# Set-up order, softmax-sum timing and VectorE main-loop order reworked in the fused attention and MoE kernel

A Trainium2 kernel in raw Bass, reviewed for correctness before it was run.

## The reference

~~~python
import numpy as np
import jax
import jax.numpy as jnp
def _softmax(x, axis=-1):
    return jax.nn.softmax(x, axis=axis)
def _gelu(x):
    return jax.nn.gelu(x, approximate=True)
def _silu(x):
    return jax.nn.silu(x)
def _sigmoid(x):
    return jax.nn.sigmoid(x)
def _layernorm(x, axis=-1, eps=1e-05):
    m = jnp.mean(x, axis=axis, keepdims=True)
    v = jnp.var(x, axis=axis, keepdims=True)
    return (x - m) / jnp.sqrt(v + eps)
def _scatter_add(tgt, idx, src, axis=0):
    return tgt.at[idx].add(src)
def _segment_sum(src, seg, n):
    return jax.ops.segment_sum(src, seg, n)
kernel_name = 'mk_prb_d1_jaxref_r8_9b9305'
def setup_inputs(seed: int=0):
    np.random.seed(seed)
    _w = jnp.asarray
    def _L0_attn_setup():
        import jax, jax.numpy as jnp
        import numpy as np
        ROPE_THETA = 10000.0
        def rope(t, rot_dim):
            S = t.shape[-2]
            half = rot_dim // 2
            inv_freq = 1.0 / ROPE_THETA ** (jnp.arange(0, rot_dim, 2, dtype=jnp.float32) / rot_dim)
            freqs = jnp.arange(S, dtype=jnp.float32)[:, None] * inv_freq[None, :]
            freqs = jnp.repeat(freqs, 2, axis=-1)
            cos, sin = (jnp.cos(freqs), jnp.sin(freqs))
            t_rot, t_pass = (t[..., :rot_dim], t[..., rot_dim:])
            x = t_rot.reshape(*t_rot.shape[:-1], half, 2)
            rh = jnp.stack([-x[..., 1], x[..., 0]], axis=-1).reshape(t_rot.shape)
            t_rot = t_rot * cos + rh * sin
            return jnp.concatenate([t_rot, t_pass], axis=-1)
        def feature_map(x):
            norm = jnp.sqrt(jnp.sum(x * x, axis=-1, keepdims=True))
            return x / jnp.maximum(norm, 1e-12)
        key = jax.random.key(seed)
        kx, kwi, kwo = jax.random.split(key, 3)
        B, S, D = (8, 512, 256)
        scale = 0.02
        return {'X': jax.random.normal(kx, (B, S, D), dtype=jnp.float32), 'W_in': jax.random.normal(kwi, (3 * D, D), dtype=jnp.float32) * scale, 'b_in': jnp.zeros((3 * D,), dtype=jnp.float32), 'W_out': jax.random.normal(kwo, (D, D), dtype=jnp.float32) * scale, 'b_out': jnp.zeros((D,), dtype=jnp.float32)}
    _L0_attn_in = _L0_attn_setup()
    def _L0_ffn_setup():
        import jax, jax.numpy as jnp
        import numpy as np
        E = 64
        K = 6
        CAP = 64
        SCALE = 1.0
        H = 256
        I = 96
        SI = I * 2
        B, S = (2, 128)
        def _moe(x, gate_w, gate_up_proj, down_proj, shared_gate_w, shared_up_w, shared_down_w):
            b, s, h = x.shape
            T = b * s
            xf = x.reshape(T, h)
            scores = jax.nn.softmax(xf @ gate_w.T, axis=-1)
            topk_w, topk_idx = jax.lax.top_k(scores, K)
            topk_w = topk_w * SCALE
            flat_e = topk_idx.reshape(-1)
            order = jnp.argsort(flat_e)
            sorted_e = flat_e[order]
            sorted_tok = (order // K).astype(jnp.int32)
            sorted_w = topk_w.reshape(-1)[order]
            counts = jnp.zeros((E,), jnp.int32).at[flat_e].add(1)
            offsets = jnp.cumsum(counts) - counts
            pos = jnp.arange(T * K, dtype=jnp.int32) - offsets[sorted_e]
            buf_tok = jnp.full((E, CAP), T, jnp.int32).at[sorted_e, pos].set(sorted_tok, mode='drop')
            buf_w = jnp.zeros((E, CAP), x.dtype).at[sorted_e, pos].set(sorted_w, mode='drop')
            xp = jnp.concatenate([xf, jnp.zeros((1, h), x.dtype)], axis=0)
            gx = xp[buf_tok]
            gu = jnp.einsum('ech,ehi->eci', gx, gate_up_proj)
            g, u = jnp.split(gu, 2, axis=-1)
            hid = jax.nn.silu(g) * u
            eo = jnp.einsum('eci,eih->ech', hid, down_proj) * buf_w[..., None]
            routed = jnp.zeros((T + 1, h), x.dtype).at[buf_tok.reshape(-1)].add(eo.reshape(-1, h))[:T]
            shared = jax.nn.silu(xf @ shared_gate_w.T) * (xf @ shared_up_w.T) @ shared_down_w.T
            return (routed + shared).reshape(b, s, h)
        key = jax.random.key(seed)
        ks = jax.random.split(key, 7)
        x = jax.random.normal(ks[0], (B, S, H), jnp.float32)
        gate_w = jax.random.normal(ks[1], (E, H), jnp.float32) * 0.02
        gate_up_proj = jax.random.normal(ks[2], (E, H, 2 * I), jnp.float32) * 0.02
        down_proj = jax.random.normal(ks[3], (E, I, H), jnp.float32) * 0.02
        shared_gate_w = jax.random.normal(ks[4], (SI, H), jnp.float32) * 0.02
        shared_up_w = jax.random.normal(ks[5], (SI, H), jnp.float32) * 0.02
        shared_down_w = jax.random.normal(ks[6], (H, SI), jnp.float32) * 0.02
        return dict(x=x, gate_w=gate_w, gate_up_proj=gate_up_proj, down_proj=down_proj, shared_gate_w=shared_gate_w, shared_up_w=shared_up_w, shared_down_w=shared_down_w)
    _L0_ffn_in = _L0_ffn_setup()
    _d = {'L0_attn_X': _L0_attn_in['X'], 'L0_attn_W_in': _L0_attn_in['W_in'], 'L0_attn_b_in': _L0_attn_in['b_in'], 'L0_attn_W_out': _L0_attn_in['W_out'], 'L0_attn_b_out': _L0_attn_in['b_out'], 'L0_ffn_gate_w': _L0_ffn_in['gate_w'], 'L0_ffn_gate_up_proj': _L0_ffn_in['gate_up_proj'], 'L0_ffn_down_proj': _L0_ffn_in['down_proj'], 'L0_ffn_shared_gate_w': _L0_ffn_in['shared_gate_w'], 'L0_ffn_shared_up_w': _L0_ffn_in['shared_up_w'], 'L0_ffn_shared_down_w': _L0_ffn_in['shared_down_w']}
    _x0 = _d['L0_attn_X']
    _d['L0_attn_X'] = jax.random.normal(jax.random.fold_in(jax.random.key(seed), 1), (2, 1024, 256), dtype=_x0.dtype)
    del _x0
    return _d
def reference(L0_attn_X, L0_attn_W_in, L0_attn_b_in, L0_attn_W_out, L0_attn_b_out, L0_ffn_gate_w, L0_ffn_gate_up_proj, L0_ffn_down_proj, L0_ffn_shared_gate_w, L0_ffn_shared_up_w, L0_ffn_shared_down_w):
    def _L0_attn_ref(X, W_in, b_in, W_out, b_out):
        import jax, jax.numpy as jnp
        import numpy as np
        ROPE_THETA = 10000.0
        def rope(t, rot_dim):
            S = t.shape[-2]
            half = rot_dim // 2
            inv_freq = 1.0 / ROPE_THETA ** (jnp.arange(0, rot_dim, 2, dtype=jnp.float32) / rot_dim)
            freqs = jnp.arange(S, dtype=jnp.float32)[:, None] * inv_freq[None, :]
            freqs = jnp.repeat(freqs, 2, axis=-1)
            cos, sin = (jnp.cos(freqs), jnp.sin(freqs))
            t_rot, t_pass = (t[..., :rot_dim], t[..., rot_dim:])
            x = t_rot.reshape(*t_rot.shape[:-1], half, 2)
            rh = jnp.stack([-x[..., 1], x[..., 0]], axis=-1).reshape(t_rot.shape)
            t_rot = t_rot * cos + rh * sin
            return jnp.concatenate([t_rot, t_pass], axis=-1)
        def feature_map(x):
            norm = jnp.sqrt(jnp.sum(x * x, axis=-1, keepdims=True))
            return x / jnp.maximum(norm, 1e-12)
        D = X.shape[-1]
        QKV = jnp.einsum('bsd,ed->bse', X, W_in) + b_in
        Q, K, V = jnp.split(QKV, 3, axis=-1)
        rot_dim = D // 2
        Q = rope(Q, rot_dim)
        K = rope(K, rot_dim)
        A = jnp.sum(feature_map(K) * V, axis=-2)
        Y = A[:, None, :] * Q
        Y = jnp.einsum('bsd,ed->bse', Y, W_out) + b_out
        return Y + X
    def _L0_ffn_ref(x, gate_w, gate_up_proj, down_proj, shared_gate_w, shared_up_w, shared_down_w):
        import jax, jax.numpy as jnp
        import numpy as np
        E = 64
        K = 6
        CAP = 64
        SCALE = 1.0
        H = 256
        I = 96
        SI = I * 2
        B, S = (2, 128)
        def _moe(x, gate_w, gate_up_proj, down_proj, shared_gate_w, shared_up_w, shared_down_w):
            b, s, h = x.shape
            T = b * s
            xf = x.reshape(T, h)
            scores = jax.nn.softmax(xf @ gate_w.T, axis=-1)
            topk_w, topk_idx = jax.lax.top_k(scores, K)
            topk_w = topk_w * SCALE
            flat_e = topk_idx.reshape(-1)
            order = jnp.argsort(flat_e)
            sorted_e = flat_e[order]
            sorted_tok = (order // K).astype(jnp.int32)
            sorted_w = topk_w.reshape(-1)[order]
            counts = jnp.zeros((E,), jnp.int32).at[flat_e].add(1)
            offsets = jnp.cumsum(counts) - counts
            pos = jnp.arange(T * K, dtype=jnp.int32) - offsets[sorted_e]
            buf_tok = jnp.full((E, CAP), T, jnp.int32).at[sorted_e, pos].set(sorted_tok, mode='drop')
            buf_w = jnp.zeros((E, CAP), x.dtype).at[sorted_e, pos].set(sorted_w, mode='drop')
            xp = jnp.concatenate([xf, jnp.zeros((1, h), x.dtype)], axis=0)
            gx = xp[buf_tok]
            gu = jnp.einsum('ech,ehi->eci', gx, gate_up_proj)
            g, u = jnp.split(gu, 2, axis=-1)
            hid = jax.nn.silu(g) * u
            eo = jnp.einsum('eci,eih->ech', hid, down_proj) * buf_w[..., None]
            routed = jnp.zeros((T + 1, h), x.dtype).at[buf_tok.reshape(-1)].add(eo.reshape(-1, h))[:T]
            shared = jax.nn.silu(xf @ shared_gate_w.T) * (xf @ shared_up_w.T) @ shared_down_w.T
            return (routed + shared).reshape(b, s, h)
        return _moe(x, gate_w, gate_up_proj, down_proj, shared_gate_w, shared_up_w, shared_down_w)
    x = L0_attn_X
    xn = _layernorm(x, axis=-1)
    x = x + _L0_attn_ref(xn, L0_attn_W_in, L0_attn_b_in, L0_attn_W_out, L0_attn_b_out) + _L0_ffn_ref(xn, L0_ffn_gate_w, L0_ffn_gate_up_proj, L0_ffn_down_proj, L0_ffn_shared_gate_w, L0_ffn_shared_up_w, L0_ffn_shared_down_w)
    return x
_drawn_inputs = setup_inputs
def setup_inputs(seed=0):
    import zlib
    import numpy as np
    out = dict(_drawn_inputs(seed))
    spreads = {'L0_attn_b_in': (0.0, 0.423), 'L0_attn_b_out': (0.0, 0.8)}
    factors = {'L0_ffn_gate_w': 8.0,
     'L0_ffn_gate_up_proj': 8.0,
     'L0_ffn_down_proj': 8.0,
     'L0_ffn_shared_gate_w': 7.853,
     'L0_ffn_shared_up_w': 7.729,
     'L0_ffn_shared_down_w': 7.739}
    for name, (base, spread) in spreads.items():
        noise = np.random.default_rng([zlib.crc32(name.encode()), seed]).standard_normal(out[name].shape)
        drawn = base * np.exp(spread * noise) if base else spread * noise
        out[name] = jnp.asarray(drawn.astype(out[name].dtype))
    for name, factor in factors.items():
        out[name] = (out[name] * factor).astype(out[name].dtype)
    return out
~~~

## The kernel before

This version passed the check below.

Parts that the change does not touch are left out, as marked.

~~~python
from contextlib import ExitStack
import concourse.bass as bass
from concourse import mybir
F32 = mybir.dt.float32
F32R = mybir.dt.float32r
U32 = mybir.dt.uint32
I32 = mybir.dt.int32
ALU = mybir.AluOpType
ACT = mybir.ActivationFunctionType
AX_X = mybir.AxisListType.X
P = 128
D = 256
KD = D // P
T = 2048
NT = T // P
NG = 4
TG = NT // NG
GT = TG * P
SEQ_TILES = NT // 2
ROT = D // 2
E = 64
TOPK = 6
CAP = 64
I = 96
SI = 2 * I
NP = E // 2
NW = 3
ROW = D + E
SUMROWS = T + CAP
QKV = 3 * D
SH0 = QKV
WCOLS = SH0 + 2 * SI
EPS = 1e-5
LOWEST = -87.3
PADDED = 1.0
CHOSEN = 2.0
EARLY_T = 12
POOL_T = 6
SLOTS_T = 7
WARM_UP = 44
SCALE_AT = (4, 8)
PART = 2
B_CHUNK = (0, 1)
B_CHUNK6 = (0, 1, 4, 5, 6, 7)
B_LOGITS = (2, 3)
B_SLOTS = 3
B_GXT = 0
B_H = 1
B_EO = (2, 3)
B_QK = (4, 5)
B_V = 6
B_A = 7
B_SH = (4, 5, 6)
B_SHD = 7
B_QT = (4, 5)
B_OUT = (6, 7)
FILL = [[] for _ in range(NP)]
for _t in range(EARLY_T, NT):
    FILL[_t - EARLY_T] += [("qkv", _t)]
_at = NT - EARLY_T
FILL[_at + SCALE_AT[0]] += [("scale", 0)]
FILL[_at + SCALE_AT[1]] += [("scale", 1)]
for _g in range(NG):
    for _b in range(3):
        FILL[_at + 4 * _g + _b] += [("up", _g, _b)]
    FILL[_at + 4 * _g + 3] += [("hid", _g)]
    FILL[_at + 4 * _g + 4] += [("split", _g)]
    _i = _at + 4 * _g + (6 if _g < NG - 1 else 5)
    FILL[_i] += [("down", 2 * _g)]
    FILL[_i + 1] += [("down", 2 * _g + 1)]
_at += 4 * NG + 2
for _t in range(NT):
    FILL[_t] += [("rotq", _t)]
    FILL[_at + _t * (NP - _at) // NT] += [("qt", _t)]
def build(nc, X, W_in, b_in, W_out, b_out, gate_w, gate_up, down, sh_gate, sh_up, sh_down,
          cos_t, sin_t, out, rows, sums):
    x_d = X.rearrange("b s d -> (b s) d").rearrange("(n p) d -> p n d", p=P)
    out_d = out.rearrange("b s d -> (b s) d").rearrange("(n p) d -> p n d", p=P)
    rows_d = rows.rearrange("(n p) c -> p n c", p=P)
    order = [("norm", 0), ("gate", 0), ("x", 0), ("x", 1), ("norm", 1), ("x", 2), ("x", 3), ("logits", 0)]
    order += [("norm", 2), ("w", 0), ("x", 4), ("x", 5), ("w", 1), ("resid", 0), ("logits", 1), ("x", 6), ("x", 7), ("bias", 0)]
    order += [("exp", 0), ("logits", 2), ("w", 2), ("exp", 1), ("logits", 3), ("resid", 1), ("exp", 2), ("qkv", 0)]
    order += [("exp", 3), ("w", 3), ("key", 0), ("key", 1), ("qkv", 1), ("resid", 2), ("w", 4), ("resid", 3), ("sd", 0), ("wo", 0)]
    order += [("qkv", t) for t in range(2, SLOTS_T)] + [("slots", 0)] + [("qkv", t) for t in range(SLOTS_T, EARLY_T)]
    chunks = [c for c in order if c[0] in ("gate", "x", "w", "key", "sd", "wo")]
    number = {c: n for n, c in enumerate(chunks)}
    before_qkv = [c for c in order[:order.index(("qkv", 0))] if c in number]
    bank_of = {c: B_CHUNK6[n % 6] if c in before_qkv else B_CHUNK[n % 2] for n, c in enumerate(chunks)}
    freed = {c: max([m + 1 for m, d in enumerate(chunks[:n]) if bank_of[d] == bank_of[c]], default=0)
             for n, c in enumerate(chunks)}
    def lows(n):
        return sum(c[0] in ("gate", "x") for c in chunks[:n])
    with ExitStack() as ctx:
        def sb(name, shape, dt=F32):
            return ctx.enter_context(nc.sbuf_tensor(name, shape, dt))
        def sem(name):
            return ctx.enter_context(nc.semaphore(name))
        x = sb("x", [P, NT, D])
        scores = sb("scores", [P, NT, E])
        xT_hi = sb("xT_hi", [P, KD, T], F32R)
        xT_lo = sb("xT_lo", [P, KD, T], F32R)
        w_raw = sb("w_raw", [P, 12, D])
        sd_raw = sb("sd_raw", [P, KD, SI])
        wT_hi = sb("wT_hi", [P, KD, WCOLS], F32R)
        wT_lo = sb("wT_lo", [P, KD, WCOLS], F32R)
        gateT = sb("gateT", [P, KD, 2 * E], F32R)
        lg = sb("lg", [P, 2, TG, E])
        woT = sb("woT", [P, KD, D])
        woA = sb("woA", [P, 2, KD, D])
        woA_hi = sb("woA_hi", [P, 2, KD, D], F32R)
        woA_lo = sb("woA_lo", [P, 2, KD, D], F32R)
        sdT_hi = sb("sdT_hi", [P, 2, D], F32R)
        sdT_lo = sb("sdT_lo", [P, 2, D], F32R)
        ident = sb("ident", [P, P])
        ones = sb("ones", [P, P], F32R)
        bias_hl = sb("bias_hl", [P, QKV + D], F32R)
        cos = sb("cos", [P, SEQ_TILES, ROT])
        sin = sb("sin", [P, SEQ_TILES, ROT])
        stats = sb("stats", [P, NT, 6])
        mv = sb("mv", [P, NT, 2])
        var = sb("var", [P, NT])
        rstd = sb("rstd", [P, NT])
        nmr = sb("nmr", [P, NT])
        minus_half = sb("minus_half", [P, TG])
        kconst_i = sb("kconst_i", [P, NT], I32)
        kconst = sb("kconst", [P, NT])
        cpart_i = sb("cpart_i", [P, 1], I32)
        cpart = sb("cpart", [P, 1])
        base = sb("base", [P, 1])
        best = sb("best", [P, NT, 8])
        best_sh = sb("best_sh", [P, TG, 8])
        shifted = sb("shifted", [P, 2, TG, E + 2])
        marked = sb("marked", [P, TG, E + 2])
        expo = sb("expo", [P, 2, TG, E])
        esum = sb("esum", [P, NT])
        einv = sb("einv", [P, NT])
        cand = sb("cand", [P, CAP])
        other = sb("other", [E, CAP])
        slots = sb("slots", [E, 2, CAP])
        keyc = sb("keyc", [P, NP])
        tokf = sb("tokf", [P, NP])
        padc = sb("padc", [P, NP])
        from_row = sb("from_row", [P, NP], U32)
        to_row = sb("to_row", [P, NP], U32)
        q = sb("q", [P, NT, D])
        k = sb("k", [P, 3, D])
        v = sb("v", [P, 3, D])
# ... lines 148 to 159 left out
        sh_hi1 = sb("sh_hi1", [P, GT], F32R)
        qT_hi = sb("qT_hi", [P, 2, KD, P], F32R)
        qT_lo = sb("qT_lo", [P, 2, KD, P], F32R)
        gu = sb("gu", [P, NW, 2, KD, 2 * I])
        dn = sb("dn", [I, NW, 2, D])
# ... lines 165 to 175 left out
        xn = q
        bias = gx[:, :, :].rearrange("p r c -> p (r c)")[:, 0:QKV + D]
        key = woA[:, :, :, :].rearrange("p s k d -> p (s k d)").rearrange("p (j h e) -> p j h e", h=2, e=E)
        keyT = eo[:, :, :].rearrange("p r d -> p (r d)")
        ps = ctx.enter_context(nc.psum_tensor("ps", [P, 8, 512], F32))
# ... lines 181 to 235 left out
        qt_ok = sem("qt_ok")
        qhi_ok = sem("qhi_ok")
        qlo_ok = sem("qlo_ok")
        dense_ok = sem("dense_ok")
        dadd_ok = sem("dadd_ok")
        gu_in = [sem(f"gu_in{r}") for r in range(NW)]
# ... lines 242 to 259 left out
        def tiles(g):
            return range(TG * g, TG * g + TG)
        def logits(t):
            j = t % TG
            return ps[:, B_LOGITS[t // TG % 2], 2 * E * j:2 * E * j + 2 * E]
# ... lines 265 to 281 left out
        def _(sp):
# ... lines 283 to 287 left out
            for b, n in ((b_in, 0), (b_out, QKV)):
                for r in (0, 32):
                    sp.dma_start(bias[r:r + 1, n:n + b.shape[0]], b.rearrange("(a n) -> a n", a=1)).then_inc(bias_in, 16)
            def weights(i):
                if i >= NW:
# ... lines 293 to 339 left out
        def _(pool):
# ... lines 341 to 370 left out
            def weight_low(n, c):
                pool.wait_ge(hi_ok, number[c] + 1)
                stage = w_stage[:, n % 2, :]
                if c[0] == "w":
                    cols = w_cols(c[1])
                    m = cols.stop - cols.start
                    pool.tensor_tensor(wT_lo[:, :, cols], stage[:, 0:KD * m].rearrange("p (k m) -> p k m", k=KD),
                                       wT_hi[:, :, cols].bitcast(F32), ALU.subtract).then_inc(wlo_ok, 1)
                else:
                    st = stage.rearrange("p (k m) -> p k m", k=2)
                    done(pool.tensor_tensor(sdT_lo[:, 0, :], st[:, 0, :], sdT_hi[:, 0, :].bitcast(F32), ALU.subtract))
                    pool.tensor_tensor(sdT_lo[0:SI - P, 1, :], st[0:SI - P, 1, :],
                                       sdT_hi[0:SI - P, 1, :].bitcast(F32), ALU.subtract).then_inc(wlo_ok, 1)
            def inverse_norms(t, n):
                pool.wait_ge(qkv_copied, t + n)
# ... lines 386 to 389 left out
            for g in range(NG):
                rstds(g)
            for c in order:
                if c[0] == "resid":
                    residual(c[1])
                    n_resid += 1
                elif c[0] == "exp":
                    group_scores(c[1])
                    n_scores += 1
                elif c[0] in ("w", "sd"):
                    weight_low(n_low, c)
                    n_low += 1
                elif c[0] == "bias":
                    pool.wait_ge(wlo_ok, n_low)
                    if n_scores:
# ... lines 405 to 407 left out
                    pool.wait_ge(bias_hi_ok, 1)
                    pool.tensor_tensor(bias_hl[32:33, :], bias[32:33, :], bias_hl[32:33, :].bitcast(F32),
                                       ALU.subtract).then_inc(bias_ok, 1)
                    pool.wait_ge(bias_ok, 1)
                elif c[0] == "qkv":
                    if c[1] == 0:
                        pool.wait_ge(table_in, 32)
# ... lines 415 to 436 left out
            for i in range(NP):
                if i + 6 < NP:
                    gather(i + 6)
                for f in FILL[i - 1] if i else []:
                    if f[0] == "qkv":
                        inverse_norms(f[1], 1)
                pool.wait_ge(eo_ok, i + 1)
# ... lines 444 to 450 left out
        def _(act):
# ... lines 452 to 465 left out
            n_low = 0
            for c in order:
                if c[0] in ("gate", "x", "w", "key", "sd", "wo"):
                    n = number[c]
                    bank = ps[:, bank_of[c], :]
                    act.wait_ge(chunk_ok, n + 1)
                if c[0] == "norm":
                    act.wait_ge(nmr_ok, c[1] + 1)
                    for t in tiles(c[1]):
                        act.activation(xn[:, t, :], x[:, t, :], ACT.Identity, bias=nmr[:, t:t + 1],
                                       scale=rstd[:, t:t + 1]).then_inc(xn_ok, 1)
                elif c[0] == "gate":
                    act.activation(gateT[:, :, 0:E], bank[:, 0:KD * E].rearrange("p (k e) -> p k e", k=KD),
# ... lines 479 to 482 left out
                elif c[0] == "w":
# ... lines 484 to 490 left out
                    n_low += 1
                elif c[0] == "bias":
                    act.wait_ge(bias_in, 64)
                    act.wait_ge(vconst_ok, 5)
                    act.activation(bias_hl[0:33, :], bias[0:33, :], ACT.Copy).then_inc(bias_hi_ok, 1)
                elif c[0] == "sd":
                    act.wait_ge(wlo_ok, n_low - 1)
                    b2 = bank.rearrange("p (k m) -> p k m", k=2)
# ... lines 499 to 510 left out
                    act.activation(spare[:, :], ident[:, 0:1], ACT.Silu)
                elif c[0] == "wo":
                    act.activation(woT[:, :, :], bank.rearrange("p (k m) -> p k m", k=KD), ACT.Copy).then_inc(hi_ok, 1)
                elif c[0] == "key":
                    act.activation(keyT[:, 4 * P * c[1]:4 * P * c[1] + 4 * P], bank, ACT.Copy).then_inc(hi_ok, 1)
                elif c[0] == "exp":
                    g = c[1]
                    if g >= 2:
                        act.wait_ge(scores_ok, g - 1)
                    for j in range(TG):
                        t = TG * g + j
                        act.wait_ge(shifted_ok, t + 1)
                        act.activation(expo[:, g % 2, j, :], shifted[:, g % 2, j, 0:E], ACT.Exp,
                                       accum_out=esum[:, t:t + 1]).then_inc(exp_ok, 1)
                elif c[0] == "qkv":
                    qkv_copy(c[1])
            def gxT_copy(i):
# ... lines 528 to 537 left out
            def q_high(t):
                act.wait_ge(qt_ok, t + 1)
                if t >= 2:
                    act.wait_ge(dense_ok, t - 1)
                act.activation(qT_hi[:, t % 2, :, :], ps[:, B_QT[t % 2], 0:D].rearrange("p (k c) -> p k c", k=KD),
                               ACT.Copy).then_inc(qhi_ok, 1)
            gxT_copy(0)
            silu(0)
            gxT_copy(1)
            for i in range(NP):
# ... lines 548 to 552 left out
                act.activation(hidT[:, :], ps[0:I, B_GXT, D:D + P], ACT.Copy).then_inc(hidT_ok, 1)
                qts = [f[1] for f in FILL[i] if f[0] == "qt"]
                for t in qts[:1]:
                    q_high(t)
                if i + 1 < NP:
                    silu(i + 1)
                for f in FILL[i]:
                    if f[0] == "qkv":
                        qkv_copy(f[1])
                    elif f[0] == "hid":
# ... lines 563 to 568 left out
                    elif f[0] == "split":
# ... lines 570 to 576 left out
                        act.activation(sh_hi[0:SI - P, 1, :], sh_hid[0:SI - P, 1, :], ACT.Copy).then_inc(shhi_ok, 1)
                for t in qts[1:]:
                    q_high(t)
            for n in range(NT // PART):
# ... lines 581 to 586 left out
        def _(pe):
# ... lines 588 to 610 left out
            pe.wait_ge(gate_in, 16)
            for c in order:
                if c[0] in ("gate", "x", "w", "key", "sd", "wo"):
                    n = number[c]
                    bank = ps[:, bank_of[c], :]
# ... lines 616 to 628 left out
                elif c[0] == "w":
# ... lines 630 to 636 left out
                    tr.then_inc(chunk_ok, 1)
                elif c[0] == "sd":
                    pe.wait_ge(sd_in, 16)
                    for b in range(2):
                        pe.transpose(bank[:, P * b:P * b + P], sd_raw[:, b, 0:P], ident[:, :])
                        tr = pe.transpose(bank[0:SI - P, D + P * b:D + P * b + P], sd_raw[:, b, P:SI], ident[:, :])
                    tr.then_inc(chunk_ok, 1)
                elif c[0] == "wo":
                    pe.wait_ge(wout_in, 16)
                    for kd in range(KD):
# ... lines 647 to 649 left out
                    tr.then_inc(chunk_ok, 1)
                elif c[0] == "key":
                    pe.wait_ge(marked_ok, NG)
                    for j in range(4):
                        tr = pe.transpose(bank[:, P * j:P * j + P],
                                          key[:, 4 * c[1] + j, :, :].rearrange("p h e -> p (h e)"), ident[:, :])
                    tr.then_inc(chunk_ok, 1)
                elif c[0] == "logits":
                    g = c[1]
                    n = number[("x", 2 * g + 1)]
# ... lines 660 to 663 left out
                    for t in tiles(g):
                        o = logits(t)
                        mms = [(a[:, kd, P * t:P * t + P], gateT[:, kd, :]) for kd in range(KD) for a in (xT_hi, xT_lo)]
                        for m, (a, b) in enumerate(mms):
                            mm = pe.matmul(o, a, b, start=(m == 0), stop=(m == len(mms) - 1))
                    mm.then_inc(logits_ok, 1)
                elif c[0] == "qkv":
                    project(c[1])
                elif c[0] == "slots":
# ... lines 673 to 714 left out
            def q_transposes(t):
                pe.wait_ge(qrot_ok, t + 1)
                pe.wait_ge(shid_ok, 2 * NG)
                if t >= 2:
                    pe.wait_ge(qhi_ok, t - 1)
                    pe.wait_ge(qlo_ok, t - 1)
                for kd in range(KD):
                    tr = pe.transpose(ps[:, B_QT[t % 2], 0:D][:, P * kd:P * kd + P], q[:, t, P * kd:P * kd + P], ident[:, :])
                tr.then_inc(qt_ok, 1)
            def dense(t):
                pe.wait_ge(qlo_ok, t + 1)
                pe.wait_ge(woa_ok, 1 + t // SEQ_TILES)
                if t == 1:
# ... lines 728 to 731 left out
                mms = [(a[:, t % 2, kd, :], b[:, s, kd, :])
                        for kd in range(KD) for a, b in passes(qT_hi, qT_lo, woA_hi, woA_lo)]
                for m, (a, b) in enumerate(mms):
                    mm = pe.matmul(ps[:, B_OUT[t % 2], 0:D], a, b, start=(m == 0), stop=(m == len(mms) - 1))
                mm.then_inc(dense_ok, 1)
            pe.wait_ge(hi_ok, len(chunks))
            pe.wait_ge(index_ok, 1)
# ... lines 739 to 751 left out
            for i in range(NP):
                if i + 2 < NP:
                    gx_transposes(i + 2)
                qts = [f[1] for f in FILL[i] if f[0] == "qt"]
                for t in qts[:1]:
                    q_transposes(t)
                pe.wait_ge(hid_ok, i + 1)
                pe.transpose(ps[0:I, B_GXT, D:D + P], hid[:, :], ident[:, :]).then_inc(ht_ok, 1)
                if i + 1 < NP:
                    up(i + 1)
                for f in FILL[i]:
                    if f[0] == "qkv":
                        project(f[1])
                    elif f == ("scale", 0):
                        pe.wait_ge(a_ok, NT)
                        for j in range(4):
# ... lines 768 to 772 left out
                    elif f[0] == "down":
                        shared_down(f[1])
                for t in qts[1:]:
                    q_transposes(t)
                for t in qts:
                    if t:
                        dense(t - 1)
# ... lines 780 to 790 left out
        def _(dve):
# ... lines 792 to 813 left out
            def normalise(g):
                dve.wait_ge(rstd_ok, g + 1)
                dve.wait_ge(xn_ok, TG * g)
                for t in tiles(g):
                    dve.tensor_scalar(xn[:, t, :], x[:, t, :], mv[:, t, 0:1], rstd[:, t:t + 1],
                                      ALU.subtract, ALU.mult).then_inc(xn_ok, 1)
            def low_part(c):
                n = number[c]
                bank = ps[:, bank_of[c], :]
                dve.wait_ge(hi_ok, n + 1)
                if c[0] == "gate":
                    dve.tensor_tensor(gateT[:, :, E:2 * E], bank[:, 0:KD * E].rearrange("p (k e) -> p k e", k=KD),
                                      gateT[:, :, 0:E].bitcast(F32), ALU.subtract).then_inc(lo_ok, 1)
                else:
                    g, kd = c[1] // 2, c[1] % 2
                    s = slice(GT * g, GT * g + GT)
                    dve.tensor_tensor(xT_lo[:, kd, s], bank, xT_hi[:, kd, s].bitcast(F32), ALU.subtract).then_inc(lo_ok, 1)
            def choose(g):
                dve.wait_ge(logits_ok, g + 1)
                if g >= 2:
                    dve.wait_ge(shifted_ok, TG * (g - 1))
                halves = ps[:, B_LOGITS[g % 2], :].rearrange("p (t h e) -> p t h e", h=2, e=E)
                done(dve.tensor_copy(lg[:, g % 2, :, :], halves[:, :, 0, :]))
                dve.tensor_tensor(lg[:, g % 2, :, :], lg[:, g % 2, :, :], halves[:, :, 1, :], ALU.add).then_inc(lg_ok, 1)
                dve.wait_ge(lg_ok, g + 1)
                for j, t in enumerate(tiles(g)):
                    n = step(dve.max(best[:, t, :], lg[:, g % 2, j, :]))
                dve.wait_ge(vstep, n)
                if g >= 2:
                    dve.wait_ge(exp_ok, TG * (g - 1))
                for j, t in enumerate(tiles(g)):
                    dve.tensor_scalar(shifted[:, g % 2, j, 0:E], lg[:, g % 2, j, :], best[:, t, 0:1], LOWEST,
                                      ALU.subtract, ALU.max).then_inc(shifted_ok, 1)
                s = slice(TG * g, TG * g + TG)
                done(dve.tensor_tensor(best_sh[:, :, 0:TOPK], best[:, s, 0:TOPK],
                                       best[:, s, 0:1].to_broadcast([P, TG, TOPK]), ALU.subtract))
                done(dve.tensor_scalar(best_sh[:, :, 0:TOPK], best_sh[:, :, 0:TOPK], LOWEST, None, ALU.max))
                dve.wait_ge(shifted_ok, TG * g + TG)
                for j in range(TG):
                    n = step(dve.match_replace(marked[:, j, :], best_sh[:, j, :], shifted[:, g % 2, j, :], CHOSEN))
                dve.wait_ge(vstep, n)
                j0 = TG * g % SEQ_TILES
                dve.scalar_tensor_tensor(out=key[:, j0:j0 + TG, g // 2, :], in0=marked[:, :, 0:E], scalar=CHOSEN,
                                         in1=kconst[:, s].unsqueeze(2).to_broadcast([P, TG, E]),
                                         op0=ALU.is_equal, op1=ALU.mult).then_inc(marked_ok, 1)
            def invert_sums(g):
                s = slice(TG * g, TG * g + TG)
                dve.wait_ge(exp_ok, TG * g + TG)
                dve.reciprocal(einv[:, s], esum[:, s]).then_inc(einv_ok, 1)
            dve.memset(zeros[:, :], 0.0).then_inc(vconst_ok, 1)
            dve.memset(bias[0:33, :], 0.0).then_inc(vconst_ok, 1)
            n = step(dve.memset(shifted[:, :, :, E:E + 2], PADDED))
            n = step(dve.memset(best_sh[:, :, TOPK:8], PADDED))
            dve.memset(bias_hl[:, :].bitcast(F32), 0.0).then_inc(vconst_ok, 1)
            n = step(dve.memset(ones[:, :].bitcast(F32), 1.0))
            dve.memset(sdT_lo[SI - P:P, 1, :].bitcast(F32), 0.0).then_inc(vconst_ok, 1)
            dve.memset(sh_hi1[SI - P:P, :].bitcast(F32), 1.0).then_inc(vconst_ok, 1)
            dve.wait_ge(iota_ok, 1)
            n = step(dve.tensor_copy(kconst[:, :], kconst_i[:, :]))
            n = step(dve.tensor_copy(cpart[:, :], cpart_i[:, :]))
            dve.wait_ge(vstep, n)
            layer_stats(0)
            layer_stats(1)
            minus_mean(0)
            layer_stats(2)
            minus_mean(1)
            low_part(("gate", 0))
            low_part(("x", 0))
            low_part(("x", 1))
            layer_stats(3)
            minus_mean(2)
            low_part(("x", 2))
            low_part(("x", 3))
            normalise(3)
            choose(0)
            low_part(("x", 4))
            low_part(("x", 5))
            choose(1)
            low_part(("x", 6))
            low_part(("x", 7))
            invert_sums(0)
            choose(2)
            invert_sums(1)
            choose(3)
            invert_sums(2)
            invert_sums(3)
            dve.wait_ge(hi_ok, number[("key", 1)] + 1)
            for r in range(CAP // 8):
                done(dve.max(cand[:, 8 * r:8 * r + 8], keyT[:, :]))
                if r + 1 < CAP // 8:
                    done(dve.match_replace(keyT[:, :], cand[:, 8 * r:8 * r + 8], keyT[:, :], -1.0))
            done(dve.tensor_copy(other[:, :], cand[E:2 * E, ::-1]))
            for copy in range(2):
                n = step(dve.tensor_tensor(slots[:, copy, :], cand[0:E, :], other[:, :], ALU.max))
            dve.wait_ge(vstep, n)
            dve.sem_inc(slots_ok, 1)
            dve.wait_ge(slotsT_ok, 1)
            slotsT = ps[:, B_SLOTS, 0:E].rearrange("c (i two) -> c i two", two=2)
            n = step(dve.tensor_copy(keyc[0:CAP, :], slotsT[0:CAP, :, 0]))
            done(dve.tensor_copy(keyc[CAP:P, :], slotsT[CAP:P, :, 1]))
            n = step(dve.tensor_scalar(tokf[:, :], keyc[:, :], -1.0, float(T), ALU.mult, ALU.add))
            done(dve.tensor_scalar(padc[:, :], keyc[:, :], 0.0, cpart[:, :], ALU.is_equal, ALU.mult))
            n = step(dve.tensor_scalar(from_row[:, :], tokf[:, :], float(T - 1), None, ALU.min))
            done(dve.scalar_tensor_tensor(out=to_row[:, :], in0=padc[:, :], scalar=base[:, :], in1=keyc[:, :],
                                          op0=ALU.add, op1=ALU.subtract))
            dve.sem_inc(index_ok, 1)
            def scale_wout(s):
                if s == 0:
                    dve.wait_ge(aT_ok, 1)
                    dve.wait_ge(hi_ok, number[("wo", 0)] + 1)
                    dve.tensor_copy(acol[:, :], ps[:, B_A, 0:4]).then_inc(acol_ok, 1)
                    dve.wait_ge(acol_ok, 1)
                for kd in range(KD):
                    a = acol[:, 2 * s + kd:2 * s + kd + 1]
                    n = step(dve.tensor_scalar(woA[:, s, kd, :], woT[:, kd, :], a, None, ALU.mult))
                dve.wait_ge(vstep, n)
                done(dve.tensor_copy(woA_hi[:, s, :, :], woA[:, s, :, :]))
                dve.tensor_tensor(woA_lo[:, s, :, :], woA[:, s, :, :], woA_hi[:, s, :, :].bitcast(F32),
                                  ALU.subtract).then_inc(woa_ok, 1)
            dve.wait_ge(table_in, 32)
            dve.wait_ge(kv_ok, POOL_T)
            def accumulate(t):
                s = t // SEQ_TILES
                dve.wait_ge(kv_ok, t + 1)
                dve.wait_ge(rnorm_ok, t + 1)
                if t:
                    dve.wait_ge(a_ok, t)
                if t % SEQ_TILES == 0:
                    dve.tensor_scalar(acc[:, s, :], kv[:, t % POOL_T, :], rnorm[:, t:t + 1], None, ALU.mult).then_inc(a_ok, 1)
                else:
                    dve.scalar_tensor_tensor(out=acc[:, s, :], in0=kv[:, t % POOL_T, :], scalar=rnorm[:, t:t + 1],
                                             in1=acc[:, s, :], op0=ALU.mult, op1=ALU.add).then_inc(a_ok, 1)
            for t in range(POOL_T):
                accumulate(t)
            for t in range(POOL_T, EARLY_T - 1):
                rotate_k(dve, done, t)
                if t - POOL_T >= 2:
                    accumulate(t - 2)
            def take_scores(i):
                dve.wait_ge(gx_in[i % 4], 16 * (i // 4 + 1))
                if i >= 4:
                    dve.wait_ge(hid_ok, i - 3)
                for e in range(2):
                    s = slice(CAP * e, CAP * e + CAP)
                    dve.tensor_copy(wsl[s, i % 4:i % 4 + 1], gx[s, i % 4, D + 2 * i + e:D + 2 * i + e + 1]).then_inc(wsl_ok, 1)
            def hidden(i):
                dve.wait_ge(sg_ok, i + 1)
                dve.wait_ge(wsl_ok, 2 * i + 2)
                if i:
                    dve.wait_ge(ht_ok, i)
                dve.scalar_tensor_tensor(out=hid[:, :], in0=sg[:, :], scalar=wsl[:, i % 4:i % 4 + 1],
                                         in1=ps[:, B_H, I:2 * I], op0=ALU.mult, op1=ALU.mult).then_inc(hid_ok, 1)
            def output(i):
                dve.wait_ge(down_ok, i + 1)
                if i >= 4:
                    dve.wait_ge(scattered, 16 * (i - 3))
                dve.tensor_copy(eo[:, i % 4, :], ps[:, B_EO[i % 2], 0:D]).then_inc(eo_ok, 1)
            def add_dense(t):
                dve.wait_ge(dense_ok, t + 1)
                dve.wait_ge(shadd_ok, NT // 2)
                dve.tensor_tensor(x[:, t, :], ps[:, B_OUT[t % 2], 0:D], x[:, t, :], ALU.add).then_inc(dadd_ok, 1)
            take_scores(0)
            take_scores(1)
            rotate_k(dve, done, EARLY_T - 1)
            hidden(0)
            for t in range(EARLY_T - 3, EARLY_T):
                accumulate(t)
            for i in range(NP):
                if i:
                    output(i - 1)
                for f in FILL[i - 2] if i >= 2 else []:
                    if f[0] == "qkv":
                        accumulate(f[1])
                for f in FILL[i - 1] if i else []:
                    if f[0] == "qkv":
                        rotate_k(dve, done, f[1])
                    elif f[0] == "scale":
                        scale_wout(f[1])
                    elif f[0] == "down":
                        t2 = f[1]
                        xx = x[:, 2 * t2:2 * t2 + 2, :]
                        dve.wait_ge(shd_ok, t2 + 1)
                        dve.wait_ge(resid_ok, NG)
                        dve.tensor_tensor(xx, ps[:, B_SHD, :].rearrange("p (n d) -> p n d", n=2), xx,
                                          ALU.add).then_inc(shadd_ok, 1)
                if i + 2 < NP:
                    take_scores(i + 2)
                if i + 1 < NP:
                    hidden(i + 1)
                for f in FILL[i]:
                    if f[0] == "rotq":
                        t = f[1]
                        dve.wait_ge(qkv_copied, t + 1)
                        if t:
                            dve.wait_ge(qrot_ok, t)
                        rotate(dve, done, q[:, t, :], rot_q, *tables(t)).then_inc(qrot_ok, 1)
                    elif f[0] == "hid":
                        g = f[1]
                        dve.wait_ge(silu_ok, 2 * g + 1)
                        if g:
                            dve.wait_ge(shhi_ok, 2 * g)
                            dve.wait_ge(shlo_ok, 2 * g)
                        dve.tensor_tensor(sh_hid[:, 0, :], sh_sg[:, 0, :], ps[:, B_SH[2], :], ALU.mult).then_inc(shid_ok, 1)
                        dve.wait_ge(silu_ok, 2 * g + 2)
                        dve.tensor_tensor(sh_hid[0:SI - P, 1, :], sh_sg[0:SI - P, 1, :], ps[SI - P:P, B_SH[1], :],
                                          ALU.mult).then_inc(shid_ok, 1)
                    elif f[0] == "split":
                        g = f[1]
                        dve.wait_ge(shhi_ok, 2 * g + 1)
                        if g:
                            dve.wait_ge(shd_ok, 2 * g)
                        dve.tensor_tensor(sh_lo[:, :], sh_hid[:, 0, :], sh_hi[:, 0, :].bitcast(F32),
                                          ALU.subtract).then_inc(shlo_ok, 1)
                        dve.wait_ge(shhi_ok, 2 * g + 2)
                        dve.tensor_tensor(sh_hi[SI - P:P, 1, :], sh_hid[0:SI - P, 1, :],
                                          sh_hi[0:SI - P, 1, :].bitcast(F32), ALU.subtract).then_inc(shlo_ok, 1)
                    elif f[0] == "qt":
                        t = f[1]
                        dve.wait_ge(qhi_ok, t + 1)
                        if t >= 2:
                            dve.wait_ge(dense_ok, t - 1)
                        dve.tensor_tensor(qT_lo[:, t % 2, :, :], ps[:, B_QT[t % 2], 0:D].rearrange("p (k c) -> p k c", k=KD),
                                          qT_hi[:, t % 2, :, :].bitcast(F32), ALU.subtract).then_inc(qlo_ok, 1)
                        if t >= 2:
                            add_dense(t - 2)
            add_dense(NT - 2)
            output(NP - 1)
            add_dense(NT - 1)
            dve.wait_ge(dadd_ok, NT)
            for n in range(NT // PART):
                s = slice(PART * n, PART * n + PART)
                dve.wait_ge(sum_in[n], 32)
                dve.tensor_tensor(x[:, s, :], x[:, s, :], q[:, s, :], ALU.add).then_inc(half_sum, 1)
                dve.wait_ge(half_sum, n + 1)
                dve.tensor_tensor(x[:, s, :], x[:, s, :], w_raw[:, PART * (n % 4):PART * (n % 4) + PART, :],
                                  ALU.add).then_inc(total_ok, 1)
_INS = ['L0_attn_X', 'L0_attn_W_in', 'L0_attn_b_in', 'L0_attn_W_out', 'L0_attn_b_out', 'L0_ffn_gate_w',
        'L0_ffn_gate_up_proj', 'L0_ffn_down_proj', 'L0_ffn_shared_gate_w', 'L0_ffn_shared_up_w',
        'L0_ffn_shared_down_w']
_OUTS = [((2, 1024, 256), 'float32')]
def rope_tables(seq, rot):
    import numpy as _np
    inv = (1.0 / _np.float32(10000.0) ** (_np.arange(0, rot, 2, dtype=_np.float32) / _np.float32(rot))).astype(_np.float32)
    angle = _np.repeat(_np.arange(seq, dtype=_np.float32)[:, None] * inv[None, :], 2, axis=-1)
    sign = _np.where(_np.arange(rot) % 2 == 0, _np.float32(-1), _np.float32(1))
    return _np.cos(angle).astype(_np.float32), (_np.sin(angle) * sign).astype(_np.float32)
def kernel(**inputs):
    import numpy as _np
    import concourse.bacc as _bacc
    from concourse import mybir as _mybir
    from concourse.bass_utils import run_bass_kernel_spmd as _run
    nc = _bacc.Bacc("TRN2", target_bir_lowering=False, num_devices=1)
    arrays, args = {}, []
    named = [(name, _np.ascontiguousarray(inputs[name])) for name in _INS]
    named += list(zip(("cos_table", "sin_table"), rope_tables(1024, 128)))
    for name, a in named:
        arrays[f"in_{name}_dram"] = a
        args.append(nc.dram_tensor(f"in_{name}_dram", a.shape, _mybir.dt.from_np(a.dtype), kind="ExternalInput").ap())
    for i, (shape, dtype) in enumerate(_OUTS):
        dt = _mybir.dt.from_np(_np.dtype(dtype))
        args.append(nc.dram_tensor(f"out_{i}_dram", shape, dt, kind="ExternalOutput").ap())
    rows = nc.dram_tensor("token_rows", (T, ROW), _mybir.dt.float32, kind="Internal").ap()
    sums = nc.dram_tensor("expert_sums", (2 * SUMROWS, D), _mybir.dt.float32, kind="Internal").ap()
    build(nc, *args, rows, sums)
    r = _run(nc, [arrays], core_ids=[0])
    return r.results[0]["out_0_dram"]
~~~

## The change

The shared `order` list is rearranged. The residual adds run earlier on GpSimd, the expert-key transposes come before the last softmax group and the shared-expert weights, and the two remaining weight chunks run back to back. VectorE starts the slot search without waiting for the last exponentials, inverting that group's sums after the first search round. In the main loop, the scaling of `W_out` moves one trip earlier, and the first low-part subtraction of a trip runs before that trip's `hidden`. The aim is shorter stalls on the path to the gathers and fewer PE waits for `qlo_ok`, with the arithmetic unchanged.

~~~diff
--- before.py
+++ after.py
@@ -77,11 +77,11 @@
     x_d = X.rearrange("b s d -> (b s) d").rearrange("(n p) d -> p n d", p=P)
     out_d = out.rearrange("b s d -> (b s) d").rearrange("(n p) d -> p n d", p=P)
     rows_d = rows.rearrange("(n p) c -> p n c", p=P)
     order = [("norm", 0), ("gate", 0), ("x", 0), ("x", 1), ("norm", 1), ("x", 2), ("x", 3), ("logits", 0)]
-    order += [("norm", 2), ("w", 0), ("x", 4), ("x", 5), ("w", 1), ("resid", 0), ("logits", 1), ("x", 6), ("x", 7), ("bias", 0)]
-    order += [("exp", 0), ("logits", 2), ("w", 2), ("exp", 1), ("logits", 3), ("resid", 1), ("exp", 2), ("qkv", 0)]
-    order += [("exp", 3), ("w", 3), ("key", 0), ("key", 1), ("qkv", 1), ("resid", 2), ("w", 4), ("resid", 3), ("sd", 0), ("wo", 0)]
+    order += [("resid", 0), ("resid", 1), ("norm", 2), ("w", 0), ("x", 4), ("x", 5), ("w", 1), ("logits", 1), ("x", 6), ("x", 7)]
+    order += [("bias", 0), ("exp", 0), ("logits", 2), ("w", 2), ("exp", 1), ("logits", 3), ("resid", 2), ("exp", 2)]
+    order += [("qkv", 0), ("key", 0), ("key", 1), ("exp", 3), ("w", 3), ("w", 4), ("qkv", 1), ("resid", 3), ("sd", 0), ("wo", 0)]
     order += [("qkv", t) for t in range(2, SLOTS_T)] + [("slots", 0)] + [("qkv", t) for t in range(SLOTS_T, EARLY_T)]
     chunks = [c for c in order if c[0] in ("gate", "x", "w", "key", "sd", "wo")]
     number = {c: n for n, c in enumerate(chunks)}
     before_qkv = [c for c in order[:order.index(("qkv", 0))] if c in number]
@@ -895,14 +895,15 @@
             choose(2)
             invert_sums(1)
             choose(3)
             invert_sums(2)
-            invert_sums(3)
             dve.wait_ge(hi_ok, number[("key", 1)] + 1)
             for r in range(CAP // 8):
                 done(dve.max(cand[:, 8 * r:8 * r + 8], keyT[:, :]))
                 if r + 1 < CAP // 8:
                     done(dve.match_replace(keyT[:, :], cand[:, 8 * r:8 * r + 8], keyT[:, :], -1.0))
+                if r == 0:
+                    invert_sums(3)
             done(dve.tensor_copy(other[:, :], cand[E:2 * E, ::-1]))
             for copy in range(2):
                 n = step(dve.tensor_tensor(slots[:, copy, :], cand[0:E, :], other[:, :], ALU.max))
             dve.wait_ge(vstep, n)
@@ -967,8 +968,14 @@
                 dve.wait_ge(down_ok, i + 1)
                 if i >= 4:
                     dve.wait_ge(scattered, 16 * (i - 3))
                 dve.tensor_copy(eo[:, i % 4, :], ps[:, B_EO[i % 2], 0:D]).then_inc(eo_ok, 1)
+            def q_low(t):
+                dve.wait_ge(qhi_ok, t + 1)
+                if t >= 2:
+                    dve.wait_ge(dense_ok, t - 1)
+                dve.tensor_tensor(qT_lo[:, t % 2, :, :], ps[:, B_QT[t % 2], 0:D].rearrange("p (k c) -> p k c", k=KD),
+                                  qT_hi[:, t % 2, :, :].bitcast(F32), ALU.subtract).then_inc(qlo_ok, 1)
             def add_dense(t):
                 dve.wait_ge(dense_ok, t + 1)
                 dve.wait_ge(shadd_ok, NT // 2)
                 dve.tensor_tensor(x[:, t, :], ps[:, B_OUT[t % 2], 0:D], x[:, t, :], ALU.add).then_inc(dadd_ok, 1)
@@ -986,10 +993,8 @@
                         accumulate(f[1])
                 for f in FILL[i - 1] if i else []:
                     if f[0] == "qkv":
                         rotate_k(dve, done, f[1])
-                    elif f[0] == "scale":
-                        scale_wout(f[1])
                     elif f[0] == "down":
                         t2 = f[1]
                         xx = x[:, 2 * t2:2 * t2 + 2, :]
                         dve.wait_ge(shd_ok, t2 + 1)
@@ -997,12 +1002,17 @@
                         dve.tensor_tensor(xx, ps[:, B_SHD, :].rearrange("p (n d) -> p n d", n=2), xx,
                                           ALU.add).then_inc(shadd_ok, 1)
                 if i + 2 < NP:
                     take_scores(i + 2)
+                qts = [f[1] for f in FILL[i] if f[0] == "qt"]
+                for t in qts[:1]:
+                    q_low(t)
                 if i + 1 < NP:
                     hidden(i + 1)
                 for f in FILL[i]:
-                    if f[0] == "rotq":
+                    if f[0] == "scale":
+                        scale_wout(f[1])
+                    elif f[0] == "rotq":
                         t = f[1]
                         dve.wait_ge(qkv_copied, t + 1)
                         if t:
                             dve.wait_ge(qrot_ok, t)
@@ -1026,17 +1036,13 @@
                                           ALU.subtract).then_inc(shlo_ok, 1)
                         dve.wait_ge(shhi_ok, 2 * g + 2)
                         dve.tensor_tensor(sh_hi[SI - P:P, 1, :], sh_hid[0:SI - P, 1, :],
                                           sh_hi[0:SI - P, 1, :].bitcast(F32), ALU.subtract).then_inc(shlo_ok, 1)
-                    elif f[0] == "qt":
-                        t = f[1]
-                        dve.wait_ge(qhi_ok, t + 1)
-                        if t >= 2:
-                            dve.wait_ge(dense_ok, t - 1)
-                        dve.tensor_tensor(qT_lo[:, t % 2, :, :], ps[:, B_QT[t % 2], 0:D].rearrange("p (k c) -> p k c", k=KD),
-                                          qT_hi[:, t % 2, :, :].bitcast(F32), ALU.subtract).then_inc(qlo_ok, 1)
-                        if t >= 2:
-                            add_dense(t - 2)
+                for t in qts:
+                    if t > qts[0]:
+                        q_low(t)
+                    if t >= 2:
+                        add_dense(t - 2)
             add_dense(NT - 2)
             output(NP - 1)
             add_dense(NT - 1)
             dve.wait_ge(dadd_ok, NT)
~~~

## The check

The check is the build for the chip, then a run in the instruction-level simulator with its race detector on. The run must end, and the outputs must be finite and agree with the reference within bounds. The ways it can end:

A. it passes
B. a data race: two accesses to the same memory (SBUF, PSUM or DRAM) that nothing orders, a PSUM bank conflict among them
C. a semaphore race: a wait that different increments can meet, or an increment or clear that is not ordered with a wait and can change what the wait sees
D. deadlock or hang: instructions wait on each other for ever, whether the build finds the cycle, the simulator stops, or the run times out
E. NaN or inf turns up in an output or on the way
F. wrong values: finite, but they differ from the reference by more than the check allows
G. a read of memory that was never written or still holds another tile's data, or an access out of bounds
H. the build refuses the kernel: no space, an operand or instruction that the hardware rules do not allow, or a check of the builder such as low-precision accumulation
I. the chip stops the program with an error

## The review, before the run

All synchronisation is by hand, so the main risk is a cycle of waits or an ordering that held only by accident.

**Chunk numbers and banks.**
- The new numbering is gate 0, x0–x3 1–4, w0 5, x4 6, x5 7, w1 8, x6 9, x7 10, w2 11, key0 12, key1 13, w3 14, w4 15, sd 16, wo 17. `before_qkv` still ends at w2.
- key0, w3 and sd use bank 0; key1, w4 and wo use bank 1. `freed` gives 7, 8, 13, 14, 15, 16 for chunks 12–17, each the previous user of that bank.
- ACT increments `hi_ok` in the same list order. Visible waits use `number[c] + 1`, so DVE's key wait becomes 14.
- key0 lands on the bank last read by `low_part(("x", 4))`. That does not rest on the `lo_ok` part of the common chunk wait, which is not shown: PE's `marked_ok` 4 wait, from `choose(3)` later on DVE, also covers that read. The old key0 followed x5 in bank 1 and was covered by the same `marked_ok` wait.

**Staging.** w3 and w4 are now adjacent. The stage alternates on `n % 2`, so w4 needs GpSimd to have finished w2. GpSimd does w2 before exp 1, so this closes. sd needs w3's low part, which follows exp 3 on GpSimd.

**Possible cycle at exp 3.**
- `invert_sums(3)` now follows `hi_ok` 14, and GpSimd exp 3 waits for `einv_ok` 4.
- ACT reaches key1 after qkv 0. PE's key transposes need `marked_ok` 4, from `choose(3)`. That needs `exp_ok` 8, from exp 0 and 1 only.
- ACT exp 3 needs `scores_ok` 2, from GpSimd exp 1, which needs `invert_sums(1)`, before `choose(3)`.
- GpSimd reaches qkv 0 after exp 2, which needs `invert_sums(2)`, still ahead of the key wait. Nothing closes a loop.
- The reciprocal touches only `esum` and `einv`, and the search steps around it are each `done`.

**Early residuals.** GpSimd issues all `rstds` first, so the statistics no longer need `x`. Group g must wait for `xn_ok` 4(g+1), from ACT norms 0–2 and DVE `normalise(3)`. Nothing before those norms needs a GpSimd result later than `rstds`. The body of `residual` is hidden; a missing `xn_ok` wait there would now show as a race. `xn` aliases `q`, but residuals 0–2 all precede qkv 0 and the sequence stays 0, 1, 2, 3. `n_resid` rises from 1 to 2 at bias, and the counters are generic.

**`scale_wout` one trip earlier.** At i = 8 DVE runs it after `hidden(9)`. PE computes the vector in trip 8 after `up(9)`, needing `a_ok` 16; the last `accumulate(15)` ran at i = 5. Bank 7 is next written by `shared_down(0)` at i = 10. Even without an explicit wait, PE's `hid_ok` 11 there orders it after the `acol` copy. `woa_ok` still counts 1, 2.

**`q_low` before `hidden(i+1)`.**
- `qt` tiles fall at 22:[0,1], 23:[2,3], 24:[4], 25:[5,6], 26:[7], 27:[8,9], 28:[10,11], 29:[12], 30:[13,14], 31:[15].
- The first tile needs `q_high`, which follows `hidT(i)`. That needs `hidden(i)` from the previous DVE trip, not `hidden(i+1)`.
- For t ≥ 2 it also needs `dense(t-2)`, issued in an earlier PE trip.
- For a pair t, t+1, DVE runs `add_dense(t-2)` before `q_low(t+1)`. PE runs `dense(t-1)` after both transposes, which releases `q_high(t+1)`. `dense(t)` then finds its output bank free.
- At i = 23 the last `shadd_ok` is posted before `q_low(2)`, so `dense(1)` and `add_dense(0)` are satisfied.
- Counts: `qlo_ok` 16; `dadd_ok` 14 in the loop plus 2.
- Banks 4 and 5: `q_low` waits on `qhi_ok`, and the next transposes wait on both `qhi_ok` and `qlo_ok`. No new bank overlap appears.

**Gathers.** `take_scores(i+2)` stays ahead of `q_low`, so `gx` slots are released no later in program order.

**Numerics and reads.** Operands, dtypes and shapes are the same. Both `scale` entries are still handled exactly once.

Least trusted: the unseen waits in `residual` and `qkv_copy`, now that the residuals run so much earlier.

Chances: A 87%, B 5%, C 1%, D 4%, E 0.5%, F 1%, G 0.5%, H 0.5%, I 0.5%.

Forecast: A

## The result

The version passed the check.

## Which parts matter

Each of these was run through the same check:

- the change without its part at lines 81 to 83 (from `order += [("norm", 2), ("w", 0), ("x", 4), ("x", 5), ("w", 1), ("resid`) of the kernel before: passed the check
- the change without its part at lines 1004 to 1038 (from `if f[0] == "rotq":`) of the kernel before: deadlocked ("DeadlockException: Deadlock detected! / simulate(): machine quiescent with 37 timeline(s) still parked — deadlock: /   core 0 I-1065: parked on SemWait { wait: SyncWait { sync_type: semaphore, id: 181, ant_name: Some("ht_ok"), wait_mode: sem_ge_imm, wait_value: Some(12), wait_reg: None }, receive_overhead_ns: 4 }")

## Why

**Moved scaling and the run with a part left out.**
- The change deletes the `scale` branch from the `FILL[i - 1]` loop and adds `if f[0] == "scale":` to the `FILL[i]` loop. The run without the part at lines 1004 to 1038 keeps the deletion and drops the addition, so nothing on VectorE calls `scale_wout`. It also brings back the old `qt` branch beside the hoisted `q_low`.
- That run parked on `ht_ok` at 12. PE posts `ht_ok` once per trip, so the twelfth increment belongs to trip 11. `qt` entries begin at trip 22, so the doubled `q_low` cannot be the cause.
- `FILL` puts `("scale", 0)` at trip 8 and `("down", 0)` at trip 10. `B_A` and `B_SHD` are both bank 7, and the only printed increment of `acol_ok` is in `scale_wout(0)`. A wait for `acol_ok` in `shared_down`, whose body is left out, would stop PE in trip 10 and leave `ht_ok` at 11.
- The other printed dependence on the scaling, `woa_ok` in `dense`, is first met in PE trip 22, too late to explain 12.
- If PE stops there, VectorE in trip 11 has `dve.wait_ge(shd_ok, t2 + 1)` ahead of `hidden(12)`. The `ht_ok` waiter shown would then belong to a line left out, on another engine.

In the full change each scale runs once. In VectorE trip 8, `scale_wout(0)` follows `hidden(9)`. In PE trip 8, `up(9)` precedes the scale step, which needs `a_ok` at 16; the last `accumulate` ran in trip 5. PE trip 10 waits for `hid_ok` 11, from `hidden(10)` in VectorE trip 9, so bank 7 is written after the `acol` copy.

**`q_low` before `hidden(i + 1)`.** ACT runs `q_high(qts[0])` before `silu(i + 1)`, and PE runs `q_transposes(qts[0])` before its `hid_ok` wait. The new VectorE order follows theirs. For the first tile of a trip, where t ≥ 2, `dense(t - 2)` belongs to an earlier PE trip. For the second tile of a pair, `add_dense(t - 2)` of the first tile comes first, and `if t > qts[0]:` keeps `qlo_ok` at one increment per tile. Without that guard, `dense` could be released by the wrong increment (not run).

**Later inversion of the last sums.** `invert_sums(3)` now sits behind `hi_ok` of the second key chunk. ACT copies that chunk after `qkv 0` and before `sd`. The placing matters: `sd` on ACT waits for `wlo_ok` 4, which is w3's low part, and GpSimd does that after exp 3, which must use `einv`. With `("key", 1)` moved behind `sd` in `order`, ACT, GpSimd and VectorE would wait in a ring (not run).

**Reordered set-up.** The run with the old `order` and the rest of the change passed. So the rest of the change does not need the new list to pass the check. The chunk numbers, banks and `freed` are all computed from `order`, so they move together.

**Not settled.** The bodies of `residual`, `group_scores`, `qkv_copy` and `shared_down` are left out. No run tried the hoisted `q_low` or the later inversion alone, and no timings are shown.

## On a chip

The simulator pass shows the order under one set of timings, with a race detector on the accesses that it models. The PSUM page says that two engines meeting in one bank and quadrant raise an error on the chip, and the shared bank 7 relies on semaphores, some of them in lines left out. No chip run is shown.

## The review in hindsight

The forecast was right. The steps that decided it were the trip counts: the `qt` tiles from trip 22 on, the scale at trip 8 against `shared_down(0)` at trip 10, and the walk showing that exp 3 closes no loop. All agree with the printed code.

The remark "Both `scale` entries are still handled exactly once" came last and in one line, yet it is the property whose loss deadlocked the partial run. The review noted that `hid_ok` 11 orders bank 7 "Even without an explicit wait". That is sound for the full change; the stall at `ht_ok` 12 suggests that such a wait also exists.

It named the early residuals as least trusted. The new `order` passed together with the rest, so that doubt did not come true.

## What to carry to other kernels

When a step moves from one loop to another, count that it is called exactly once per entry after the edit, because the deletion and the addition are one change: the run that kept the deletion without the addition deadlocked. Find every engine that waits on a semaphore which the step alone increments, and the first trip in which it does. Where several engines walk one shared order list, check each hoisted step against the other engines' order within the same trip.
